# A change to a kernel

A Trainium2 kernel in Tile for eight cores. Each change is traced through the code before it is run; then its result is given, and at the end why.

## The inputs

From the reference program:

~~~python
kernel_name = 'mk_adj_resnorm_d1_adj_r2_4fe635'
_drawn_inputs = setup_float32
def setup_float32(seed: int=0):
    np.random.seed(seed)
    _w = jnp.asarray
    def _rec_inputs():
        import jax
        import jax.numpy as jnp
        _gk = jax.random.key(0)
        x = 7.22e-05 + 1 * jax.random.normal(jax.random.fold_in(_gk, 1), (32, 256, 256), jnp.float32)
        _a = jax.random.bernoulli(jax.random.fold_in(_gk, 2), 0.0625, (32, 256, 256))
        _a = jnp.logical_or(_a, jnp.swapaxes(_a, -1, -2))
        _a = jnp.logical_or(_a, jnp.eye(256, dtype=bool))
        _af = _a.astype(jnp.float32)
        _af = _af * jax.random.uniform(jax.random.fold_in(_gk, 3), (32, 256, 256), jnp.float32, 0.05, 1)
        adj = _af
        return (x, adj)
    x, adj = _rec_inputs()
    def _L0_gnn_setup():
        import jax, jax.numpy as jnp
        import numpy as np
        EMBED_DIM = 256
        NUM_HEADS = 8
        HEAD_DIM = EMBED_DIM // NUM_HEADS
        SCALE = HEAD_DIM ** (-0.5)
        B, S = (16, 512)
        key = jax.random.key(0)
        ks = jax.random.split(key, 12)
        init = lambda k, shape: jax.random.normal(k, shape, dtype=jnp.float32) * EMBED_DIM ** (-0.5)
        return {'x': jax.random.normal(ks[0], (B, S, EMBED_DIM), dtype=jnp.float32), 'adj_matrix': jax.random.uniform(ks[1], (B, S, S), dtype=jnp.float32), 'bond_matrix': jax.random.uniform(ks[2], (B, S, S), dtype=jnp.float32), 'Wq': init(ks[3], (EMBED_DIM, EMBED_DIM)), 'bq': jnp.zeros((EMBED_DIM,), jnp.float32), 'Wk': init(ks[4], (EMBED_DIM, EMBED_DIM)), 'bk': jnp.zeros((EMBED_DIM,), jnp.float32), 'Wv': init(ks[5], (EMBED_DIM, EMBED_DIM)), 'bv': jnp.zeros((EMBED_DIM,), jnp.float32), 'Wo': init(ks[6], (EMBED_DIM, EMBED_DIM)), 'bo': jnp.zeros((EMBED_DIM,), jnp.float32), 'seq_len': S}
    _L0_gnn_all = _L0_gnn_setup()
    _L0_gnn_in = {k: v for k, v in _L0_gnn_all.items() if k in ('Wq', 'bq', 'Wk', 'bk', 'Wv', 'bv', 'Wo', 'bo')}
    del _L0_gnn_all
    return {'x': x, 'adj': adj, 'L0_gnn_Wq': _L0_gnn_in['Wq'], 'L0_gnn_bq': _L0_gnn_in['bq'], 'L0_gnn_Wk': _L0_gnn_in['Wk'], 'L0_gnn_bk': _L0_gnn_in['bk'], 'L0_gnn_Wv': _L0_gnn_in['Wv'], 'L0_gnn_bv': _L0_gnn_in['bv'], 'L0_gnn_Wo': _L0_gnn_in['Wo'], 'L0_gnn_bo': _L0_gnn_in['bo']}
def setup_float32(seed=0):
    import zlib
    import numpy as np
    out = dict(_drawn_inputs(seed))
    spreads = {'L0_gnn_bq': (0.0, 0.457),
     'L0_gnn_bk': (0.0, 0.57),
     'L0_gnn_bv': (0.0, 0.1),
     'L0_gnn_bo': (0.0, 0.1)}
    factors = {}
    for name, (base, spread) in spreads.items():
        noise = np.random.default_rng([zlib.crc32(name.encode()), seed]).standard_normal(out[name].shape)
        drawn = base * np.exp(spread * noise) if base else spread * noise
        out[name] = jnp.asarray(drawn.astype(out[name].dtype))
    for name, factor in factors.items():
        out[name] = (out[name] * factor).astype(out[name].dtype)
    return out
def setup_inputs():
    return {k: jnp.asarray(v).astype(jnp.bfloat16) for k, v in setup_float32(0).items()}
~~~

## The kernel

This version passes the check below.

~~~python
from contextlib import ExitStack
from concourse import bass, mybir
from concourse.kernels.custom_comms.mesh import tile_mesh_allgather_device
from concourse.masks import make_identity
from concourse.replica_groups import (
    CoreAddress,
    get_dma_mask_from_physical,
    logical_to_physical_core_id,
)
BF16 = mybir.dt.bfloat16
F32 = mybir.dt.float32
AF = mybir.ActivationFunctionType
ALU = mybir.AluOpType
AX = mybir.AxisListType
POOL = mybir.EngineType.Pool
SP = mybir.EngineType.SP
B, S, E, H, D = 4, 256, 256, 8, 32
EPS = 1e-5
SCALE2 = 2.0 * D ** -0.5
CHIP = [list(range(8))]
SUM_FLOOR, SUM_CEIL = 1e-30, 1e30
CORES = ("core_a", "core_b", "hbm")
PLAN = """
Tw1 S01 cTw1:D S00 QK01 Q1 M01 eQK01:A S02 K1 M00 X01 S03 PBV eQ1:A V0 eK1:A M02 cBVP:A M03 S10 X02
QP1 X00 M10 cV0:A X03:m eQP1:A S13 QP0 S12 M13 M12 KP0 eKP0:D eQP0:A S11 X10 KP1 PV0 M11 eKP1:A V1
S20 X13:m N0 S22 WO cV1:A M20 T0 V2 cWO:A cT0:D PB X11:A cBO2:A cV2:A S21 M22 X12 X20 PV1 S23 V3 X22
R0 M21 C0 S31 X21:m st00:A N1 rs00:G M23 cV3:D T1 PV20 st01:A ev00:D ev01:A cT1:D X23:A R1 rs01:G C1
y00:A S30 N20 sh00 y01:A st10:A sh01 ev11:A T20 M31 cT20:A M30 ev10:A st11:A R20 PV21 C20 N21 st20:A
X31:m rs10:G S32 M32 S33 T21 R21 R31 X30 PV30 y10:G sh10 rs11:G ev20:A X32 y11:G M33a cT21:D sh11
C21 M33b R30 rc30 X33a cn30 rs20:G CA X33b st21:D rs21:A rca y20:G T30 CBa CB sh20 cT30:D ev21:D C30
cna ev30:D rcb cnb y21:A st30:A T31a rs30:A cT31a:D T31b cT31b:D C31a sh21 C31b y30:D st31:A sh30
rs31:A ev31:A y31:A sh31
"""
def input_shard_spec():
    return {"x": (CORES, None, None), "adj": (CORES, None, None)}
def route_to_rank0(arm):
    rank = arm.logical % 8
    me = logical_to_physical_core_id(arm.logical, 0)
    dst = logical_to_physical_core_id(arm.logical - rank, 0)
    to = CoreAddress.from_physical(dst)
    return rank, to.pnc, to.rid, get_dma_mask_from_physical(me, dst)
def arrivals_at_rank0(arm):
    dst = logical_to_physical_core_id(arm.logical, 0)
    return sum(
        get_dma_mask_from_physical(logical_to_physical_core_id(arm.logical + r, 0), dst).bit_count()
        for r in range(1, 8)
    )
def kernel(tc, ins, outs):
    nc = tc.nc
    x, adj, out = ins["x"], ins["adj"], outs[0]
    L = B - 1
    HALVED = (2, 3)
    with (
        tc.sbuf_pool(name="const", bufs=1) as const,
        tc.sbuf_pool(name="work", bufs=2) as work,
        tc.psum_pool(name="ps_s", bufs=2) as ps_s,
        tc.psum_pool(name="ps_m", bufs=3) as ps_m,
        tc.psum_pool(name="ps_c", bufs=1) as ps_c,
    ):
        wn = {k: const.tile([128, 2, E], BF16, name=f"wn_{k}") for k in "qko"}
        wTall = const.tile([128, 4, 2, E], BF16, name="wTall")
        wT = {k: wTall[:, i] for i, k in enumerate("qkvo")}
        bias = const.tile([128, 4, 2], BF16, name="bias")
        bvp = const.tile([128, 2], BF16, name="bvp")
        bo2 = const.tile([128, E], BF16, name="bo2")
        ones = const.tile([128, 128], BF16, name="ones")
        half = const.tile([128, 2], F32, name="half")
        eps = const.tile([128, 1], F32, name="eps")
        ident = const.tile([128, 128], BF16, name="ident")
        wop = const.tile([128, 2, E], BF16, name="wop")
        perm = const.tile([128, 2, 4, 2, D], BF16, name="perm")
        cent = const.tile([128, 2, E], BF16, name="cent")
        warm = const.tile([128, 256], BF16, name="warm")
        xT, aT = [
            [const.tile([128, 2, S], BF16, name=f"{n}T{b}")[:] for b in range(2)] for n in "xa"
        ]
        x23T, a23T = [const.tile([128, 2, 2 * S], BF16, name=f"{n}T23") for n in "xa"]
        for i in range(2):
            xT.append(x23T[:, :, i * S : (i + 1) * S])
            aT.append(a23T[:, :, i * S : (i + 1) * S])
        qk2 = [[const.tile([128, 2, S], BF16, name=f"qk23_{i}{g}") for g in range(2)] for i in range(2)]
        qk0 = [const.tile([128, S], BF16, name=f"qk0{i}") for i in range(2)]
        qk01 = const.tile([128, 2, S], BF16, name="qk01")
        qk1 = [const.tile([128, 2, S], BF16, name=f"qk1{i}") for i in range(2)]
        qT, kT = (
            [[qk0[i][:], qk01[:, i]], [qk1[i][:, g] for g in range(2)]]
            + [[qk2[i][g][:, n] for g in range(2)] for n in range(2)]
            for i in range(2)
        )
        va = [const.tile([128, 2, H, D + 1], BF16, name=f"va{b}") for b in range(B)]
        rall = const.tile([128, B, 2, H], F32, name="rall")
        yh = {(b, j): const.tile([128, E], BF16, name=f"yh{b}{j}") for b in range(B) for j in range(2)}
        landh = {(b, j): const.tile([128, 7, E], BF16, name=f"landh{b}{j}") for b in range(B) for j in range(2)}
        landings = [t[:] for t in landh.values()]
        safe = const.tile([128, 2], F32, name="safe")
        all_safe = const.tile([128, 8, 2], F32, name="all_safe")
        total = const.tile([128, 1], F32, name="total")
        verdict = const.tile([128, 1], mybir.dt.int32, name="verdict")
        ones32 = const.tile([128, 128], F32, name="ones32")
        ys = const.tile([128, B, 2, E], BF16, name="ys")
        every = const.tile([128, 8, B * 2 * E], BF16, name="every")
        def load_T(dst, src):
            nc.sync.dma_start_transpose(out=dst, in_=src)
        def load_w(k):
            nc.sync.dma_start(
                out=wn[k][:], in_=ins[f"L0_gnn_W{k}"][:, :].rearrange("(g p) e -> p g e", p=128)
            )
        def load_bias(i):
            src = ins[f"L0_gnn_b{'qkvo'[i]}"]
            nc.gpsimd.dma_start(out=bias[:, i], in_=src[:].rearrange("(g p) -> p g", p=128))
        nc.vector.memset(warm[:], 0.0)
        nc.scalar.preload_act_table_set("natural_log_exp_and_others")
        load_w("q")
        load_w("k")
        load_T(xT[0], x[0])
        load_T(aT[0], adj[0])
        load_T(xT[1], x[1])
        load_w("o")
        load_T(x23T[:], x[2:4].rearrange("b s e -> (b s) e"))
        load_T(wT["v"], ins["L0_gnn_Wv"][:, :])
        load_T(aT[1], adj[1])
        load_T(a23T[:], adj[2:4].rearrange("b s e -> (b s) e"))
        order = ExitStack()
        order.enter_context(tc.manual_schedule(engines={POOL}))
        make_identity(nc, ident[:])
        for i in range(4):
            load_bias(i)
        nc.vector.memset(ones[:], 1.0)
        nc.vector.memset(bo2[:], 0.0)
        nc.gpsimd.memset(half[:], -0.5)
        nc.gpsimd.memset(eps[:], EPS)
        for b in range(B):
            nc.gpsimd.memset(va[b][:, :, :, D : D + 1], 1.0)
        nc.gpsimd.memset(cent[:], -1.0 / E)
        for g in range(2):
            nc.gpsimd.tensor_scalar(
                cent[:, g, g * 128 : (g + 1) * 128], ident[:], -1.0 / E, None, op0=ALU.add
            )
        for g in range(2):
            nc.gpsimd.tensor_copy(
                wop[:, g].rearrange("p (r G d) -> p r G d", G=2, d=D),
                wn["o"][:, g].rearrange("p (G r d) -> p r G d", G=2, d=D),
            )
        nc.gpsimd.memset(ones32[:], 1.0)
        nc.gpsimd.memset(safe[:], 0.0)
        nc.gpsimd.memset(perm[:], 0.0)
        for g in range(2):
            nc.gpsimd.tensor_copy(perm[:, g, :, g], ident[:].rearrange("p (r d) -> p r d", d=D))
        def act_copy(o, i):
            nc.scalar.activation(o, i, AF.Copy)
        def dve_copy(o, i):
            nc.vector.tensor_copy(o, i)
        def transposes(p, src):
            for ec in range(2):
                for j in range(2):
                    nc.tensor.transpose(
                        p[:, ec, j * 128 : (j + 1) * 128], src[:, j, ec * 128 : (ec + 1) * 128], ident[:]
                    )
        def transpose_mm4(src):
            p = ps_m.tile([128, 2, 256], BF16, name="pt4", tag="m")
            transposes(p, src)
            return p
        def transpose4(dst, src, copy):
            copy(dst, transpose_mm4(src)[:])
        def transpose_w_mm(ks, g):
            p = ps_m.tile([128, len(ks), 2, 128], BF16, name="ptw", tag="m")
            for n, k in enumerate(ks):
                for ec in range(2):
                    nc.tensor.transpose(p[:, n, ec], wn[k][:, g, ec * 128 : (ec + 1) * 128], ident[:])
            return p
        def transpose_w_copy(ks, g, p, copy):
            i = "qkvo".index(ks[0])
            copy(wTall[:, i : i + len(ks), :, g * 128 : (g + 1) * 128], p[:])
        def transpose_w(ks, g, copy):
            transpose_w_copy(ks, g, transpose_w_mm(ks, g), copy)
        def proj_mm(which, b, g, p):
            for ec in range(2):
                nc.tensor.matmul(
                    p, wT[which][:, ec, g * 128 : (g + 1) * 128], xT[b][:, ec], start=ec == 0, stop=ec == 1
                )
        def biased_evac(dst, p, b, eng):
            if eng == "act":
                for n in range(2):
                    nc.scalar.activation(dst[:, n], p[:, n], AF.Identity, bias=b[:, n : n + 1])
            else:
                nc.vector.tensor_tensor(dst, p, b.unsqueeze(2).to_broadcast([128, 2, S]), op=ALU.add)
        def proj_qk_mm(which, b):
            p = ps_m.tile([128, 2, S], F32, name="pq", tag="m")
            for g in range(2):
                proj_mm(which, b, g, p[:, g])
            return p
        def proj_q0k0():
            pq = ps_m.tile([128, S], F32, name="pq0", tag="m")
            dummies(pq[:], 2)
            proj_mm("q", 0, 0, pq[:])
            pk = [
                ps_c.tile([128, 128], F32, name="pk0", tag="c"),
                ps_m.tile([128, 128], F32, name="pk1", tag="m"),
            ]
            cols = [slice(kc * 128, (kc + 1) * 128) for kc in range(2)]
            for p, c in zip(pk, cols):
                for ec in range(2):
                    nc.tensor.matmul(
                        p[:], wT["k"][:, ec, 0:128], xT[0][:, ec, c], start=ec == 0, stop=ec == 1
                    )
            nc.scalar.activation(qT[0][0], pq[:], AF.Identity, bias=bias[:, 0, 0:1])
            nc.vector.tensor_scalar(kT[0][0][:, cols[0]], pk[0][:], bias[:, 1, 0:1], None, op0=ALU.add)
            nc.scalar.activation(kT[0][0][:, cols[1]], pk[1][:], AF.Identity, bias=bias[:, 1, 0:1])
        def proj_qk_group_mm(b, g):
            p = ps_m.tile([128, 2, S], F32, name="pqk", tag="m")
            for i, k in enumerate("qk"):
                proj_mm(k, b, g, p[:, i])
            return p
        def proj_pair_mm(which, g):
            p = ps_m.tile([128, 2 * S], F32, name="pq2", tag="m")
            for ec in range(2):
                nc.tensor.matmul(
                    p[:], wT[which][:, ec, g * 128 : (g + 1) * 128], x23T[:, ec],
                    start=ec == 0, stop=ec == 1,
                )
            return p
        def proj_pair_evac(which, g, p, eng):
            i = "qk".index(which)
            dst, bp = qk2[i][g][:].rearrange("p b q -> p (b q)"), bias[:, i, g : g + 1]
            if eng == "act":
                nc.scalar.activation(dst, p[:], AF.Identity, bias=bp)
            else:
                nc.vector.tensor_scalar(dst, p[:], bp, None, op0=ALU.add)
        def proj_v_mm(b):
            p = ps_m.tile([128, 2, H, D], F32, name="pv", tag="m")
            for kc in range(2):
                for ec in range(2):
                    nc.tensor.matmul(
                        p[:, kc], xT[b][:, ec, kc * 128 : (kc + 1) * 128], wT["v"][:, ec],
                        start=ec == 0, stop=ec == 1,
                    )
            return p
        def prep_out_mm():
            p = ps_m.tile([128, 2, E], F32, name="pw", tag="m")
            for a in range(2):
                for g in range(2):
                    nc.tensor.matmul(
                        p[:, a], wop[:, g, a * 128 : (a + 1) * 128], cent[:, g], start=g == 0, stop=g == 1
                    )
            return p
        def prep_bias_rows_mm():
            p = ps_m.tile([128, 2], F32, name="pbv", tag="m")
            for a in range(2):
                for g in range(2):
                    nc.tensor.matmul(
                        p[:, a : a + 1], perm[:, g, 2 * a : 2 * a + 2].rearrange("p r G d -> p (r G d)"),
                        bias[:, 2, g : g + 1], start=g == 0, stop=g == 1,
                    )
            return p
        def prep_bias_mm():
            p = ps_m.tile([1, E], F32, name="pb", tag="m")
            for a in range(2):
                nc.tensor.matmul(p[:], bvp[:, a : a + 1], wT["o"][:, a], start=a == 0, stop=False)
            for g in range(2):
                nc.tensor.matmul(p[:], bias[:, 3, g : g + 1], cent[:, g], start=False, stop=g == 1)
            return p
        def unit_mm(b, u):
            if b not in HALVED:
                s = ps_s.tile([128, 2, 2, S], F32, name="s", tag="s")
                for kc in range(2):
                    for hh in range(2):
                        g, r = divmod(2 * u + hh, 4)
                        rw = slice(32 * r, 32 * r + 32)
                        nc.tensor.matmul(
                            s[:, hh, kc], kT[b][g][rw, kc * 128 : (kc + 1) * 128], qT[b][g][rw, :],
                            start=True, stop=True,
                        )
                return s
            j, a = divmod(u, 2)
            s = ps_s.tile([128, 2, 2, 2, 128], F32, name="s2", tag="s")
            for g in range(2):
                for kc in range(2):
                    for rr in range(2):
                        r = 2 * a + rr
                        rw = slice(32 * r, 32 * r + 32)
                        nc.tensor.matmul(
                            s[:, rr, g, kc], kT[b][g][rw, kc * 128 : (kc + 1) * 128],
                            qT[b][g][rw, j * 128 : (j + 1) * 128], start=True, stop=True,
                        )
            return s
        def parts(b, u):
            n = 2 if (b, u) == (L, 3) else 4
            return [slice(i, i + n) for i in range(0, 4, n)]
        def unit_mult(b, u, s, m, pieces):
            if b not in HALVED:
                nc.vector.tensor_tensor(
                    m, s[:], aT[b].unsqueeze(1).to_broadcast([128, 2, 2, S]), op=ALU.mult
                )
                return
            j, a = divmod(u, 2)
            for i in (parts(b, u)[k] for k in pieces):
                n = i.stop - i.start
                nc.vector.tensor_tensor(
                    m[:, i], s[:].rearrange("p r g k q -> p (r g) k q")[:, i],
                    aT[b][:, :, j * 128 : (j + 1) * 128].unsqueeze(1).to_broadcast([128, n, 2, 128]),
                    op=ALU.mult,
                )
        def unit_exp(b, u, m, pT, pieces):
            if b not in HALVED:
                nc.scalar.activation(pT[:, 2 * u : 2 * u + 2], m, AF.Exp, scale=SCALE2)
                return
            j, a = divmod(u, 2)
            for i in (parts(b, u)[k] for k in pieces):
                nc.scalar.activation(
                    pT[:, j, 4 * a + i.start : 4 * a + i.stop], m[:, i], AF.Exp, scale=SCALE2
                )
        def pv_tile(alt=False, n=H):
            if alt:
                return ps_m.tile([128, n, D + 1], F32, name="cm", tag="m")
            return ps_c.tile([128, n, D + 1], F32, name="c", tag="c")
        def flat(c):
            return c[:].rearrange("p h d -> p (h d)")[:, 0 : 32 * c.shape[1]]
        def pv_mm(b, j, pT, c, rows, base=0):
            for r in rows:
                for g in range(2):
                    h = 4 * g + r
                    for kc in range(2):
                        if b in HALVED:
                            lhs = pT[:, j, 2 * r + g, kc]
                        else:
                            lhs = pT[:, h, kc, j * 128 : (j + 1) * 128]
                        nc.tensor.matmul(
                            c[:, 2 * r + g - base], lhs, va[b][:, kc, h], start=kc == 0, stop=kc == 1
                        )
        def sums(bj, c, base):
            return rall[:, bj[0], bj[1], base : base + c.shape[1]].unsqueeze(2)
        def recip(bj, c, base=0):
            nc.vector.reciprocal(sums(bj, c, base), c[:, :, D : D + 1])
        def scale_heads(bj, c, o, base=0):
            nc.vector.tensor_tensor(
                o.rearrange("p (h d) -> p h d", d=D), c[:, :, 0:D],
                sums(bj, c, base).to_broadcast([128, c.shape[1], D]), op=ALU.mult,
            )
        def pv_norm(b, js, cs, outs, base=0):
            for j, c in zip(js, cs):
                recip((b, j), c, base)
            for j, c, o in zip(js, cs, outs):
                scale_heads((b, j), c, o, base)
        def ctx_T_mm(cns, blocks):
            pt = ps_m.tile([128, len(blocks), 128 * len(cns)], BF16, name="pt", tag="m")
            for i, cn in enumerate(cns):
                for k, a in enumerate(blocks):
                    nc.tensor.transpose(
                        pt[:, k, i * 128 : (i + 1) * 128], cn[:, a * 128 : (a + 1) * 128], ident[:]
                    )
            return pt
        def ctx_T_copy(pt, copy):
            cT = work.tile(list(pt.shape), BF16, name="cT", tag="cT", bufs=4)
            copy(cT[:], pt[:])
            return cT
        def ctx_T(cns, blocks, copy):
            return ctx_T_copy(ctx_T_mm(cns, blocks), copy)
        def dummies(dst, n):
            for _ in range(n):
                nc.tensor.matmul(dst, warm[:, 0:128], warm[:, 0 : dst.shape[1]], start=True, stop=True)
        def out_res(b, js, pool="m", dummy=0):
            if pool == "s":
                o = ps_s.tile([128, 4, E], F32, name="ol", tag="s")[:, 0 : len(js)]
            elif pool == "c":
                o = ps_c.tile([128, len(js), E], F32, name="oc", tag="c")
            else:
                o = ps_m.tile([128, len(js), E], F32, name="o", tag="m")
            dummies(o[:, 0], dummy)
            for i, j in enumerate(js):
                for ec in range(2):
                    nc.tensor.matmul(
                        o[:, i], xT[b][:, ec, j * 128 : (j + 1) * 128], cent[:, ec],
                        start=i + ec == 0, stop=False,
                    )
                nc.tensor.matmul(o[:, i], ones[:], bo2[:], start=False, stop=False)
            return o
        def out_ctx(o, cT, blocks=(0, 1), last=True):
            n = o.shape[1]
            for i in range(n):
                for k, a in enumerate(blocks):
                    nc.tensor.matmul(
                        o[:, i], cT[:, k, i * 128 : (i + 1) * 128], wT["o"][:, a],
                        start=False, stop=last and k == len(blocks) - 1 and i == n - 1,
                    )
        def stats_act(o):
            n = o.shape[1]
            sq = work.tile([128, E], F32, name="sqa", tag="sqa")
            ss = work.tile([128, n], F32, name="ssa", tag="ssa", bufs=4)
            for j in range(n):
                nc.scalar.activation(sq[:], o[:, j], AF.Square, accum_out=ss[:, j : j + 1])
            return ss
        def rstd_act(ss, scale):
            nc.scalar.activation(ss, ss, AF.Ln, scale=scale, bias=eps[:])
            nc.scalar.activation(ss, ss, AF.Exp, scale=-0.5)
        def count_safe():
            r = rall[:].rearrange("p b j h -> p (b j h)")
            lim = work.tile([128, B * 2 * H], F32, name="lim")
            ok = work.tile([128, B * 2 * H], F32, name="ok")
            nc.vector.tensor_scalar(lim[:], r, 1.0 / SUM_CEIL, 1.0 / SUM_FLOOR, op0=ALU.max, op1=ALU.min)
            nc.vector.tensor_tensor(ok[:], lim[:], r, op=ALU.is_equal)
            nc.vector.reduce_sum(safe[:, 0:1], ok[:], axis=AX.X)
        def load_verdict():
            p = ps_c.tile([128, 16], F32, name="pf", tag="c")
            nc.tensor.matmul(p[:], ones32[:], all_safe[:].rearrange("p r f -> p (r f)"), start=True, stop=True)
            nc.vector.reduce_sum(total[:], p[:], axis=AX.X)
            nc.vector.tensor_copy(verdict[:], total[:])
            return nc.values_load(verdict[0:1, 0:1])
        def attend_with_max(b):
            xs = work.tile([128, 2, E], BF16, name="xs", bufs=1)
            adjs = work.tile([128, 2, S], BF16, name="adjs", bufs=1)
            for t, src in ((xs, x), (adjs, adj)):
                nc.gpsimd.dma_start(out=t[:], in_=src[bass.ds(b, 1)].rearrange("b (j p) e -> p (b j) e", p=128))
            xT = work.tile([128, 2, S], BF16, name="xTx", bufs=1)
            transpose4(xT[:], xs, dve_copy)
            qk = [work.tile([128, 2, S], BF16, name=f"qkx{i}", bufs=1) for i in range(2)]
            vx = work.tile([128, 2, H, D + 1], BF16, name="vx", bufs=1)
            for i in range(2):
                for g in range(2):
                    p = ps_m.tile([128, S], F32, name="px", tag="m")
                    for ec in range(2):
                        nc.tensor.matmul(
                            p[:], wTall[:, i, ec, g * 128 : (g + 1) * 128], xT[:, ec], start=ec == 0, stop=ec == 1
                        )
                    nc.vector.tensor_scalar(qk[i][:, g], p[:], bias[:, i, g : g + 1], None, op0=ALU.add)
            p = ps_m.tile([128, 2, H, D], F32, name="pvx", tag="m")
            for kc in range(2):
                for ec in range(2):
                    nc.tensor.matmul(
                        p[:, kc], xT[:, ec, kc * 128 : (kc + 1) * 128], wT["v"][:, ec], start=ec == 0, stop=ec == 1
                    )
            dve_copy(vx[:, :, :, 0:D], p[:])
            nc.gpsimd.memset(vx[:, :, :, D : D + 1], 1.0)
            for j in range(2):
                c = ps_c.tile([128, H, D + 1], F32, name="cx", tag="c")
                for a in range(2):
                    s = ps_s.tile([128, 4, S], F32, name="sx", tag="s")
                    for n in range(4):
                        r, g = 2 * a + n // 2, n % 2
                        rw = slice(32 * r, 32 * r + 32)
                        nc.tensor.matmul(
                            s[:, n], qk[0][rw, g, j * 128 : (j + 1) * 128], qk[1][rw, g], start=True, stop=True
                        )
                    z = work.tile([128, 4, S], F32, name="zx", bufs=1)
                    top = work.tile([128, 4], F32, name="top", bufs=1)
                    e = work.tile([128, 4, S], BF16, name="ex", bufs=1)
                    nc.vector.tensor_tensor(
                        z[:], s[:], adjs[:, j].unsqueeze(1).to_broadcast([128, 4, S]), op=ALU.mult
                    )
                    nc.vector.reduce_max(top[:], z[:], axis=AX.X)
                    nc.vector.tensor_tensor(
                        z[:], z[:], top[:].unsqueeze(2).to_broadcast([128, 4, S]), op=ALU.subtract
                    )
                    nc.scalar.activation(e[:], z[:], AF.Exp, scale=SCALE2)
                    pt = ps_m.tile([128, 4, 2, 128], BF16, name="ptx", tag="m")
                    for n in range(4):
                        for kc in range(2):
                            nc.tensor.transpose(pt[:, n, kc], e[:, n, kc * 128 : (kc + 1) * 128], ident[:])
                    et = work.tile([128, 4, 2, 128], BF16, name="etx", bufs=1)
                    dve_copy(et[:], pt[:])
                    for n in range(4):
                        r, g = 2 * a + n // 2, n % 2
                        for kc in range(2):
                            nc.tensor.matmul(
                                c[:, 4 * a + n], et[:, n, kc], vx[:, kc, 4 * g + r], start=kc == 0, stop=kc == 1
                            )
                rs = work.tile([128, H, 1], F32, name="rsx", bufs=1)
                cn = work.tile([128, E], BF16, name="cnx", bufs=1)
                nc.vector.reciprocal(rs[:], c[:, :, D : D + 1])
                nc.vector.tensor_tensor(
                    cn[:].rearrange("p (h d) -> p h d", d=D), c[:, :, 0:D], rs[:].to_broadcast([128, H, D]),
                    op=ALU.mult,
                )
                cT = ctx_T([cn[:]], (0, 1), dve_copy)
                o = ps_m.tile([128, 1, E], F32, name="ox", tag="m")
                for ec in range(2):
                    nc.tensor.matmul(
                        o[:, 0], xT[:, ec, j * 128 : (j + 1) * 128], cent[:, ec], start=ec == 0, stop=False
                    )
                nc.tensor.matmul(o[:, 0], ones[:], bo2[:], start=False, stop=False)
                out_ctx(o, cT)
                ss = stats_act(o)
                rstd_act(ss[:], 1.0 / E)
                nc.scalar.activation(
                    ys[:, bass.ds(b, 1), j].rearrange("p b e -> p (b e)"), o[:, 0], AF.Copy, scale=ss[:]
                )
        def redo_with_max():
            with tc.For_i(0, B, 1) as b:
                attend_with_max(b)
            tile_mesh_allgather_device(
                tc, every[:], ys[:].rearrange("p b j e -> p (b j e)"),
                "R p f -> S p R f", replica_groups=CHIP,
            )
            nc.gpsimd.dma_start(
                out=out.rearrange("(r b) (j p) e -> p r (b j) e", b=B, p=128),
                in_=every[:].rearrange("p r (n e) -> p r n e", e=E),
            )
        with tc.collective(replica_groups=CHIP, shared_outs=[*landings, all_safe[:]], sems=17) as cc:
            ships, sent = [], []
            out_bj = out.rearrange("(r b) (j p) e -> b j p r e", b=B, p=128)
            def ship(src, mine, landing, theirs):
                sem = len(ships)
                sent.append((cc.sems[8 + sem], src))
                for arm in tc.SwitchCoreId([POOL, SP], n=128):
                    rank, pnc, rid, mask = route_to_rank0(arm)
                    if rank:
                        cc.remote_dma(
                            landing[:, rank - 1], src, remote_sem=cc.sems[sem],
                            pid=pnc, routing_id=rid, dma_engine_mask=mask,
                            local_sem=cc.sems[8 + sem],
                        )
                        if sem == 7:
                            for done, buf in sent:
                                cc.wait_inc(
                                    done, mask.bit_count(), acquire_for_writing=[buf], block_collective=True
                                )
                    else:
                        if not ships:
                            cc.wait_entry_barrier(synchronizes=landings)
                        nc.sync.dma_start(out=mine, in_=src)
                        cc.wait_inc(cc.sems[sem], arrivals_at_rank0(arm), acquire=[landing[:]])
                        for dst, part in theirs:
                            nc.sync.dma_start(out=dst, in_=part)
                ships.append(1)
            def ship_half(b, j):
                ship(
                    yh[b, j][:], out[b, j * 128 : (j + 1) * 128], landh[b, j],
                    [(out_bj[b, j][:, 1:8], landh[b, j][:])],
                )
            pTs = {}
            s_t, m_t = {}, {}
            t = {}
            cn = {
                (b, j): const.tile([128, E], BF16, name=f"cn{b}{j}") for b in range(B) for j in range(2)
            }
            def scores(b, u):
                s_t[b, u] = unit_mm(b, u)
            def masked(b, u, pieces=(0,)):
                if b not in pTs:
                    shape = [128, 2, H, 2, 128] if b in HALVED else [128, H, 2, S]
                    pTs[b] = work.tile(shape, BF16, name="pT", tag="pT")
                if (b, u) not in m_t:
                    pair = (b, u & ~1) in PAIRS
                    n, k = (8, 4) if pair else (4, 2)
                    shape = [128, n, 2, 128] if b in HALVED else [128, k, 2, S]
                    m = work.tile(shape, BF16, name="m", tag=f"m{n}", bufs=6 if pair else 2)
                    if pair:
                        m_t[b, u & ~1, "pair"] = m[:]
                        for i in range(2):
                            m_t[b, (u & ~1) + i] = m[:, i * n // 2 if b in HALVED else i * k // 2 :][
                                :, 0 : n // 2 if b in HALVED else k // 2
                            ]
                    else:
                        m_t[b, u] = m[:]
                unit_mult(b, u, s_t[b, u], m_t[b, u], pieces)
            def weights(b, u, pieces=(0,)):
                unit_exp(b, u, m_t[b, u], pTs[b], pieces)
            def weigh(b, u):
                if (b, u & ~1) not in PAIRS:
                    weights(b, u)
                elif u % 2:
                    dst = pTs[b][:, u // 2] if b in HALVED else pTs[b][:, 2 * u - 2 : 2 * u + 2]
                    nc.scalar.activation(dst, m_t[b, u & ~1, "pair"], AF.Exp, scale=SCALE2)
            def full_pv(b):
                t["PV", b] = [pv_tile(), pv_tile(alt=True)]
                for rows in ((0, 1), (2, 3)):
                    for j in range(2):
                        pv_mm(b, j, pTs[b], t["PV", b][j], rows)
            def full_norm(b):
                pv_norm(b, range(2), t["PV", b], [cn[b, j][:] for j in range(2)])
            def half_pv(b, j, alt=False, dummy=0):
                c = t["PV", b, j] = pv_tile(alt)
                dummies(flat(c), dummy)
                pv_mm(b, j, pTs[b], c, range(4))
            def quarter_pv(rows, base, dummy):
                c = t["PV", base] = pv_tile(alt=True, n=4)
                dummies(flat(c), dummy)
                pv_mm(L, 1, pTs[L], c, rows, base=base)
            def out_tile(b, j):
                return t["R", b][:, j] if b not in HALVED else t["R", b, j][:, 0]
            def stats(b, j, eng):
                o = out_tile(b, j)
                if eng == "act":
                    ss = work.tile([128, 1], F32, name="ss", tag="ss", bufs=8)
                    sq = work.tile([128, E], F32, name="sq", tag="sq")
                    nc.scalar.activation(sq[:], o, AF.Square, accum_out=ss[:])
                    t["ss", b, j] = (ss[:], 1.0 / E)
                else:
                    st = work.tile([128, 6], F32, name="st", tag="st")
                    mv = work.tile([128, 2], F32, name="mv", tag="ss", bufs=8)
                    nc.vector.bn_stats(st[:], o)
                    nc.vector.bn_aggr(mv[:], st[:])
                    t["ss", b, j] = (mv[:, 1:2], 1.0)
            def rstd(b, j, eng):
                ss, scale = t["ss", b, j]
                if eng == "act":
                    rstd_act(ss, scale)
                else:
                    nc.gpsimd.tensor_scalar(ss, ss, scale, EPS, op0=ALU.mult, op1=ALU.add)
                    nc.gpsimd.tensor_tensor(ss, ss, half[:, 0:1], op=ALU.pow)
            def evac(b, j, eng):
                if SCALED_BY[b, j] == "pool":
                    oc = t["ev", b, j] = work.tile([128, E], F32, name="oc", tag="oc", bufs=3)
                    copier(eng)(oc[:], out_tile(b, j))
            def scale(b, j, eng):
                ss = t["ss", b, j][0]
                if eng == "act":
                    nc.scalar.activation(yh[b, j][:], out_tile(b, j), AF.Copy, scale=ss)
                elif eng == "dve":
                    nc.vector.tensor_scalar(yh[b, j][:], out_tile(b, j), ss, None, op0=ALU.mult)
                else:
                    nc.gpsimd.tensor_tensor(
                        yh[b, j][:], t["ev", b, j][:], ss.to_broadcast([128, E]), op=ALU.mult
                    )
            def gather_batch(b, eng):
                oc = t["ev", b] = work.tile([128, 2, E], F32, name="ocb", bufs=1)
                copier(eng)(oc[:], t["R", b][:])
            def finish_batch(b):
                oc = t["ev", b]
                sq = work.tile([128, 2, E], F32, name="sqb", bufs=1)
                nc.gpsimd.tensor_tensor(sq[:], oc[:], oc[:], op=ALU.mult)
                n = E // 2
                while n:
                    nc.gpsimd.tensor_tensor(sq[:, :, 0:n], sq[:, :, 0:n], sq[:, :, n : 2 * n], op=ALU.add)
                    n //= 2
                ss = sq[:, :, 0]
                nc.gpsimd.tensor_scalar(ss, ss, 1.0 / E, EPS, op0=ALU.mult, op1=ALU.add)
                nc.gpsimd.tensor_tensor(ss, ss, half[:], op=ALU.pow)
                for j in range(2):
                    nc.gpsimd.tensor_tensor(
                        yh[b, j][:], oc[:, j], sq[:, j, 0:1].to_broadcast([128, E]), op=ALU.mult
                    )
            def put(key, value):
                t[key] = value
            def warmup(n):
                wp = ps_m.tile([128, 256], F32, name="wp", tag="m")
                dummies(wp[:], n)
            def copier(e):
                return act_copy if e == "act" else dve_copy
            do = {
                "Tw1": lambda e: put("Tw1", transpose_w_mm("qk", 1)),
                "cTw1": lambda e: transpose_w_copy("qk", 1, t["Tw1"], copier(e)),
                "QK01": lambda e: put("QK01", proj_qk_group_mm(0, 1)),
                "eQK01": lambda e: biased_evac(qk01[:], t["QK01"][:], bias[:, 0:2, 1], e),
                "PBV": lambda e: put("PBV", prep_bias_rows_mm()),
                "cBVP": lambda e: copier(e)(bvp[:], t["PBV"][:]),
                "WO": lambda e: put("WO", prep_out_mm()),
                "cWO": lambda e: copier(e)(wT["o"], t["WO"][:]),
                "PB": lambda e: put("PB", prep_bias_mm()),
                "cBO2": lambda e: copier(e)(bo2[0:1, :], t["PB"][:]),
                "M33a": lambda e: masked(L, 3, (0,)),
                "M33b": lambda e: masked(L, 3, (1,)),
                "X33a": lambda e: weights(L, 3, (0,)),
                "X33b": lambda e: weights(L, 3, (1,)),
                "PV30": lambda e: half_pv(L, 0, alt=True, dummy=3),
                "R30": lambda e: put(("R", L, 0), out_res(L, (0,), "s", dummy=2)),
                "R31": lambda e: put(("R", L, 1), out_res(L, (1,), "s", dummy=2)),
                "CA": lambda e: quarter_pv((0, 1), 0, 2),
                "CBa": lambda e: quarter_pv((2,), 4, 0),
                "CB": lambda e: pv_mm(L, 1, pTs[L], t["PV", 4], (3,), base=4),
                "rc30": lambda e: recip((L, 0), t["PV", L, 0]),
                "cn30": lambda e: scale_heads((L, 0), t["PV", L, 0], cn[L, 0][:]),
                "rca": lambda e: recip((L, 1), t["PV", 0]),
                "cna": lambda e: scale_heads((L, 1), t["PV", 0], cn[L, 1][:, 0:128]),
                "rcb": lambda e: recip((L, 1), t["PV", 4], 4),
                "cnb": lambda e: scale_heads((L, 1), t["PV", 4], cn[L, 1][:, 128:256], 4),
                "T31a": lambda e: put("T31a", ctx_T_mm([cn[L, 1][:]], (0,))),
                "T31b": lambda e: put("T31b", ctx_T_mm([cn[L, 1][:]], (1,))),
                "cT31a": lambda e: put("cT31a", ctx_T_copy(t["T31a"], copier(e))),
                "cT31b": lambda e: put("cT31b", ctx_T_copy(t["T31b"], copier(e))),
                "C31a": lambda e: out_ctx(t["R", L, 1], t["cT31a"], (0,), last=False),
                "C31b": lambda e: out_ctx(t["R", L, 1], t["cT31b"], (1,)),
            }
            for b in range(B):
                do[f"V{b}"] = lambda e, b=b: put(("V", b), proj_v_mm(b))
                do[f"cV{b}"] = lambda e, b=b: copier(e)(va[b][:, :, :, 0:D], t["V", b][:])
                for u in range(4):
                    do[f"S{b}{u}"] = lambda e, b=b, u=u: scores(b, u)
                    if (b, u) != (L, 3):
                        do[f"M{b}{u}"] = lambda e, b=b, u=u: masked(b, u)
                        do[f"X{b}{u}"] = lambda e, b=b, u=u: weigh(b, u)
            for k in "qk":
                w = k.upper()
                i = "qk".index(k)
                do[f"{w}1"] = lambda e, k=k: put((k, 1), proj_qk_mm(k, 1))
                do[f"e{w}1"] = lambda e, k=k, i=i: biased_evac(qk1[i][:], t[k, 1][:], bias[:, i], e)
                for g in range(2):
                    do[f"{w}P{g}"] = lambda e, k=k, g=g: put((k, "P", g), proj_pair_mm(k, g))
                    do[f"e{w}P{g}"] = lambda e, k=k, g=g: proj_pair_evac(k, g, t[k, "P", g], e)
            for b in range(2):
                do[f"PV{b}"] = lambda e, b=b: full_pv(b)
                do[f"N{b}"] = lambda e, b=b: full_norm(b)
                do[f"T{b}"] = lambda e, b=b: put(("T", b), ctx_T_mm([cn[b, j][:] for j in range(2)], (0, 1)))
                do[f"cT{b}"] = lambda e, b=b: put(("cT", b), ctx_T_copy(t["T", b], copier(e)))
                do[f"R{b}"] = lambda e, b=b: put(("R", b), out_res(b, (0, 1)))
                do[f"C{b}"] = lambda e, b=b: out_ctx(t["R", b], t["cT", b])
            for b in HALVED:
                for j in range(2):
                    i = (b, j)
                    if b != L:
                        do[f"PV{b}{j}"] = lambda e, i=i: half_pv(*i)
                        do[f"N{b}{j}"] = lambda e, i=i: pv_norm(i[0], (i[1],), (t[("PV", *i)],), (cn[i][:],))
                        do[f"R{b}{j}"] = lambda e, i=i: put(
                            ("R", *i), out_res(i[0], (i[1],), "mc"[i[1]], dummy=3 * i[1])
                        )
                    if i != (L, 1):
                        do[f"T{b}{j}"] = lambda e, i=i: put(("T", *i), ctx_T_mm([cn[i][:]], (0, 1)))
                        do[f"cT{b}{j}"] = lambda e, i=i: put(("cT", *i), ctx_T_copy(t[("T", *i)], copier(e)))
                        do[f"C{b}{j}"] = lambda e, i=i: out_ctx(t[("R", *i)], t[("cT", *i)])
            for b in range(2):
                do[f"evb{b}"] = lambda e, b=b: gather_batch(b, e)
                do[f"yb{b}"] = lambda e, b=b: finish_batch(b)
            for b in range(B):
                for j in range(2):
                    i = (b, j)
                    do[f"st{b}{j}"] = lambda e, i=i: stats(*i, e)
                    do[f"rs{b}{j}"] = lambda e, i=i: rstd(*i, e)
                    do[f"ev{b}{j}"] = lambda e, i=i: evac(*i, e)
                    do[f"y{b}{j}"] = lambda e, i=i: scale(*i, e)
                    do[f"sh{b}{j}"] = lambda e, i=i: ship_half(*i)
            with tc.manual_schedule(
                engines={mybir.EngineType.PE, mybir.EngineType.DVE, mybir.EngineType.Activation}
            ):
                warmup(10)
                transpose_w("q", 0, act_copy)
                transpose_w("k", 0, dve_copy)
                proj_q0k0()
                engines = {"A": "act", "D": "dve", "G": "pool", "m": "pair", "": None}
                steps = [(name, engines[e]) for name, _, e in (step.partition(":") for step in PLAN.split())]
                PAIRS = {(int(n[1]), int(n[2]) - 1) for n, e in steps if e == "pair"}
                SCALED_BY = {(b, j): dict(steps).get(f"y{b}{j}") for b in range(B) for j in range(2)}
                for name, eng in steps:
                    do[name](eng)
                count_safe()
            flag_sem = cc.sems[-1]
            inc = cc.remote_dma_broadcast_einops(
                all_safe[:], safe[:], remote_sem=flag_sem, repeat="R p f -> S p R f"
            )
            cc.wait_inc(flag_sem, inc, acquire=[all_safe[:]])
        order.close()
        verdict_value = load_verdict()
        with tc.If(verdict_value != 8 * 128 * B * 2 * H):
            redo_with_max()
~~~

## The check

Each version is built for the chip and then run in the instruction-level simulator with its race detector on. The run must end, and the outputs must be finite and agree with the reference within bounds. A version can fail by a data race, a semaphore race, a deadlock, NaN or inf, wrong values, a read of memory that it has not written, or a refusal by the build. The simulator fills memory that was never written with NaN and refuses most reads of bytes that still belong to an earlier tile. Tile gives a tile its slot at its first write; tiles of one tag take their slots in the order in which the code first writes them, while other ready work may be reordered; a deadlock over slots is found when the kernel is built.

## Change 1, to the kernel above

~~~diff
--- before.py
+++ after.py
@@ -21,15 +21,15 @@
 SUM_FLOOR, SUM_CEIL = 1e-30, 1e30
 CORES = ("core_a", "core_b", "hbm")
 PLAN = """
-Tw1 S01 cTw1:D S00 QK01 Q1 M01 eQK01:A S02 K1 M00 X01 S03 PBV eQ1:A V0 eK1:A M02 cBVP:A M03 S10 X02
-QP1 X00 M10 cV0:A X03:m eQP1:A S13 QP0 S12 M13 M12 KP0 eKP0:D eQP0:A S11 X10 KP1 PV0 M11 eKP1:A V1
-S20 X13:m N0 S22 WO cV1:A M20 T0 V2 cWO:A cT0:D PB X11:A cBO2:A cV2:A S21 M22 X12 X20 PV1 S23 V3 X22
-R0 M21 C0 S31 X21:m st00:A N1 rs00:G M23 cV3:D T1 PV20 st01:A ev00:D ev01:A cT1:D X23:A R1 rs01:G C1
-y00:A S30 N20 sh00 y01:A st10:A sh01 ev11:A T20 M31 cT20:A M30 ev10:A st11:A R20 PV21 C20 N21 st20:A
-X31:m rs10:G S32 M32 S33 T21 R21 R31 X30 PV30 y10:G sh10 rs11:G ev20:A X32 y11:G M33a cT21:D sh11
-C21 M33b R30 rc30 X33a cn30 rs20:G CA X33b st21:D rs21:A rca y20:G T30 CBa CB sh20 cT30:D ev21:D C30
-cna ev30:D rcb cnb y21:A st30:A T31a rs30:A cT31a:D T31b cT31b:D C31a sh21 C31b y30:D st31:A sh30
-rs31:A ev31:A y31:A sh31
+Tw1 S01 cTw1:D QK01 eQK01:A M01 S00 Q1 X01 eQ1:A M00 K1 S02 QP1 X00 S03 eK1:D M02 V2 eQP1:A KP1 M03
+cV2:A X02 eKP1:A S12 KP0 S13 M12 X03:m eKP0:D QP0 V0 cV0:A S11 eQP0:A M13 WO cWO:A S10 PBV M11 PV0
+M10 V1 X13:m S23 cBVP:A cV1:A N0 X11:m S22 PB cBO2:A X12 V3 T0 M23 cV3:A S21 M22 X22 cT0:A M21 X10
+PV1 S20 X23:m R0 C0 N1 T1 st00:A PV21 M20 rs00:G ev01:A cT1:D S32 ev00:A X20 st01:A N21 S33 R1 C1
+y00:D X21:m PV20 M33a rs01:G M32 sh00 N20 M33b S30 st10:A ev10:A T20 R20 cT20:D st11:A M30 C20
+ev11:A X33a X32 S31 X33b st20:A T21 M31 y01:G R21 ev20:A CA CBa CB cT21:D C21 X30 rcb sh01 X31:A R31
+rca cnb cna st21:D T31b rs10:G cT31b:D T31a y10:G rs21:A cT31a:D PV30 sh10 rs11:G rc30 ev21:D cn30
+y21:A C31a C31b y11:G T30 sh11 ev31:A st31:A R30 rs20:G y20:G cT30:D rs31:A C30 y31:A sh20 sh21
+st30:A ev30:D sh31 rs30:A y30:A sh30
 """
 def input_shard_spec():
     return {"x": (CORES, None, None), "adj": (CORES, None, None)}
~~~

### Trace

1. The diff has one hunk, the `PLAN` string, taken line by line.
 - Lines 1–2: reorder batch 0/1 projections; `eK1` moves A to D, and `V2`, `QP1`, `KP1` come early. Tags "m" (3 slots of one bank), "s" (2 slots of two banks); `qk1`, `qk2`, `va`.
 - Lines 3–4: `X11` becomes a pair (`X11:m`). Touches `pTs[1]`, tags "m8" and "m4", `bvp`, `bo2`, `wT["o"]`.
 - Lines 5–6: `X23:m` becomes a pair; `y00` goes to D, `cT0` to A, `cT20` to D. Touches tags "m", "c", "cT", "oc".
 - Lines 6–7: `X31` is no longer a pair; `y01` goes to G; `M33a M32 M33b M30` move ahead of `X33a X32 X33b`. Tag "m4", 2 slots.
 - Lines 8–11: tail reordered; `T31b` precedes `T31a`; `y21`, `y30` on A; ships end with `sh31 sh30`. Touches R30/R31 in "s", semaphores 6 and 7.

2. Completeness. Scores, masks and exponentials for all 16 units are present, with (3,3) split in a and b. V, cV, R, C, st, rs, y and sh occur for every batch or half, and both T31 pieces and copies are there. Each `t[...]` key is put before it is taken, for example `CBa` before `CB`, and `st21:D` before `rs21:A`. No Python lookup fails.

3. Pairs. `PAIRS` becomes (0,2), (1,2), (1,0), (2,2), (2,0). Does any exponential precede half its input? X03 follows M02 and M03; X13 follows M12 and M13; X11 follows M11 and M10; X23 follows M23 and M22; X21 follows M21 and M20. The even members are no-ops by `elif u % 2`. For X11, `pTs[b][:, 2 * u - 2 : 2 * u + 2]` is 0:4, four heads, matching a [128,4,2,256] tile. X31:A and X30 take `weights` singly, since (3,0) is no pair. "m8" serves five tiles in 6 slots, so it never waits.

4. Tag "s". S01 and S00 fill both slots. S02 follows M01 and M00. S12, S13 follow M02, M03. S11 follows M12; S10 follows M13; S23, S22 follow M11, M10. S21 follows M23; S20 follows M22 and M21; S32, S33 follow M20. S30 follows M32 and M33b; S31 finds only S30 before it, and M30 has come by then anyway. R31 follows M31, and R30 is then the second live tile. At no write are two older tiles unread in plan order.

5. Tag "m". At V2 the live tiles are QP1 and V2, since `eK1:D` precedes. KP1 follows `eQP1`. At V1 they are PBV, the alternate PV0 and V1: exactly three. PB follows `cBVP`, `cV1` and N0. V3 and T0 coexist, then `cV3`, `cT0` free them before PV1's alternate. R0 is read by st00, ev01, st01 and y00, all before T20. T20, R20 and R1 make three. `ev11` frees R1 before T21; `ev20` frees R20 before CA; T21, CA and CBa make three. T31b follows cnb and cna. PV30 follows `cT31a`. It closes.

6. Tag "c", one slot: PV0 is freed at N0 before PV1; N1 precedes PV21; N21 precedes PV20; N20 precedes R21; y21, the last read of R21, precedes `load_verdict`. Closed.

7. Tag "m4", 2 slots. First-write order is (0,1), (0,0), (3,3), (3,2), (3,0), (3,1). X01 and X00 precede M33a and M32. M30, however, is third while (3,3) and (3,2) are unread, and X33a, X32, X33b come later in the plan. Does M30 on VectorE block them? ScalarE's run up to X33b is st10, ev10, st11, ev11, X33a, X32, X33b. These need C1 (fed by `cT1:D`), M33a, M32 and M33b, all queued before M30. The `ev11` tile is the third "oc", so needs no wait. pT for batch 3 takes the slot freed by PV0 or PV1, both earlier. Nothing in that run needs VectorE after M30 or TensorE work that depends on M30, so whichever of the two slots is reused gets freed. The Trainium skill gives ScalarE its own instruction stream (the architecture page), so it advances while VectorE waits. M31 then follows X33b in the plan. No cycle.

8. "oc", 3 slots: ev01, ev10, ev11, ev20. The fourth needs y01 finished on GpSimd. Its queue is rs00, rs01, sh00, y01; sh00 needs `y00:D`, which needs rs00. None waits on ev20, and `y01:G` precedes `ev20:A`. On rank 0 `sh00` may delay y01 until other cores ship, but their sh00 needs nothing from later work there. Closed. ev00, ev21, ev30 and ev31 do nothing because `SCALED_BY` is not "pool" for them; the pool-scaled four each have an evacuation.

9. "cT" has 4 slots: cT0, cT1, cT20, cT21, cT31b, cT31a, cT30. C0 precedes the fifth write, C1 the sixth, C20 the seventh. "ss" has 8 slots for 8 tiles.

10. Producers. QP and KP need weight group 1 from `cTw1` and group 0 from the prelude. S12 needs eQ1 and eK1; S23 needs all four pair evacuations, and `eQP0` is the last, earlier. PB reads `bvp` and `wT["o"]`, after cBVP and cWO; R0 follows cBO2. PV21 reads half 1, units 2 and 3, after X23; PV20 follows X21. CA reads rows 0,1 from X32; CBa row 2 from X33a; CB row 3 from X33b. PV30 follows X30 and X31. T31b reads columns 128:256, from cnb.

11. New operands. `eK1:D` runs `nc.vector.tensor_tensor(dst, p, b.unsqueeze(2)...)`: one PSUM fp32 input, one SBUF bf16 broadcast, SBUF output; the skill's PSUM page permits one PSUM tensor input for VectorE. `y01:G` reads only SBUF `oc` and `ss`, so GpSimd never touches PSUM.

12. Accumulation of R31: `out_res` issues the start matmul after its dummies, then C31a with `last=False`, then C31b stops; other groups lie in other banks. R30 starts later in its own two-bank slot. st31 follows C31b. No group's bits are cleared midway.

13. Ships run 00, 01, 10, 11, 20, 21, 31, 30 on every core, so index 6 pairs with (3,1) and 7 with (3,0) on sender and rank 0 alike. Each follows its y. The final send waits on all eight entries of `sent`. Could rank 0 mix arrivals? Each ship has its own `cc.sems[sem]`, so no increment meets another wait.

14. Weighing: no fault was found. The riskiest access is M30 reusing an "m4" slot ahead of its readers in plan order, closed by `X33a X32 S31 X33b` depending only on earlier VectorE steps. The remaining doubt is a build that dislikes such look-ahead. The forecast is a pass.

Verdict before the run: it passes the check (chance of passing: 88 in 100).

### Result

The version passed the check.

## Why change 1 passed

A near version deadlocked:

~~~text
concourse.bass_interp.DeadlockException: Deadlock detected!
Tile qk01_136 (needed by I-269, InstActivation from kernel.py::184) is waiting for a slot of tag 'qk01' (without tag= or offset=, a tile's tag is its name) of pool 'const' (bufs=1); all of that tag's slots are held by qk01_135.
If the tiles on a line above must be live at the same time, raise bufs= for their tag or give some of them another tag.
Core 0, ins I-270, InstActivation from kernel.py::184 deadlocked waiting for instruction I-269, InstActivation from kernel.py::184 to start in instruction I-270
[cut]
~~~

From that version to this one:

~~~diff
--- before.py
+++ after.py
@@ -22,13 +22,13 @@
 CORES = ("core_a", "core_b", "hbm")
 PLAN = """
-Tw1 S01 cTw1:D QK01 eQK01:A K1 Q1 M01 S02 X01 eQ1:A WO eK1:D S03 KP0 M02 M03 S00 V0 M00 cWO:A X02
-eKP0:A cV0:A PBV cBVP:A S13 QP0 S10 M13 KP1 M10 X03:A eQP0:A eKP1:A X00 S12 QP1 S11 PB M12 PV0
-eQP1:A S23 V1 cBO2:A M11 S22 X13:m N0 cV1:A T0 M23 R0 cT0:D X10 S21 C0 X11:m X12 M22 st00:A st01:A
-V2 S20 PV1 X22 rs00:G rs01:G ev01:A M21 S30 M20 ev00:A y00:A sh00 X20 y01:A R1 cV2:A N1 S31 M30
-X23:A X21:m T1 cT1:D PV21 C1 N21 S32 sh01 st11:A M31 st10:A PV20 N20 ev11:A ev10:A V3 X30 T20 cV3:D
-cT20:D T21 S33 M32 M33a X31:m cT21:A R20 C20 rs11:G PV30 y11:G R21 sh11 C21 rc30 st20:A rs10:G y10:G
-R30 X32 M33b st21:A X33a ev20:A X33b sh10 rs20:G y20:D sh20 CA ev21:D R31 cn30 rs21:G T30 CBa rca
-cna cT30:D T31a CB C30 y21:A st30:A cT31a:D rs30:A ev30:A rcb y30:A cnb T31b cT31b:D sh21 C31a C31b
-st31:A ev31:A sh30 rs31:A y31:A sh31
+Tw1 S01 cTw1:D QK01 eQK01:A M01 S00 Q1 X01 eQ1:A M00 K1 S02 QP1 X00 S03 eK1:D M02 V2 eQP1:A KP1 M03
+cV2:A X02 eKP1:A S12 KP0 S13 M12 X03:m eKP0:D QP0 V0 cV0:A S11 eQP0:A M13 WO cWO:A S10 PBV M11 PV0
+M10 V1 X13:m S23 cBVP:A cV1:A N0 X11:m S22 PB cBO2:A X12 V3 T0 M23 cV3:A S21 M22 X22 cT0:A M21 X10
+PV1 S20 X23:m R0 C0 N1 T1 st00:A PV21 M20 rs00:G ev01:A cT1:D S32 ev00:A X20 st01:A N21 S33 R1 C1
+y00:D X21:m PV20 M33a rs01:G M32 sh00 N20 M33b S30 st10:A ev10:A T20 R20 cT20:D st11:A M30 C20
+ev11:A X33a X32 S31 X33b st20:A T21 M31 y01:G R21 ev20:A CA CBa CB cT21:D C21 X30 rcb sh01 X31:A R31
+rca cnb cna st21:D T31b rs10:G cT31b:D T31a y10:G rs21:A cT31a:D PV30 sh10 rs11:G rc30 ev21:D cn30
+y21:A C31a C31b y11:G T30 sh11 ev31:A st31:A R30 rs20:G y20:G cT30:D rs31:A C30 y31:A sh20 sh21
+st30:A ev30:D sh31 rs30:A y30:A sh30
 """
 def input_shard_spec():
~~~

The place where it could most easily have broken is one slot shared by two tiles. `qk0 = [const.tile([128, S], BF16, name=f"qk0{i}") for i in range(2)]` names its second tile qk01, and the next line makes another with `name="qk01"`. Pool `const` has `bufs=1`, and the message states that a tile's tag is its name. So `eQK01`, the first write of the second tile, must wait until every reader of `kT[0][0]` has finished. By `g, r = divmod(2 * u + hh, 4)`, those readers are S00 and S01.

In the near version, the TensorE order was `S01`, `QK01`, ..., `S02`, ..., `S03`, ..., `S00`. S02 reads group 1, which `eQK01` writes, so S00 sat behind S02, S02 behind `eQK01`, and `eQK01` behind S00. The message shows the ScalarE end: I-269 wants qk01_136 while qk01_135 holds the slot, and I-270, likely the second activation of `biased_evac`, waits for I-269.

Here `eQK01:A M01 S00 Q1 X01 eQ1:A M00 K1 S02` puts S00 ahead of S02 on TensorE. S00 needs only the earlier `proj_q0k0` results and the second "s" slot, nothing queued behind `eQK01` on ScalarE. The passing kernel was protected by `S00 QK01 Q1 M01 eQK01:A`.

The trace in hindsight. The forecast was right, but the trace never tested the deciding risk: no step mentions that `qk0[1]` and `qk01` share a tag. Step 10 traces S12 and S23 to their producers but not S02 to `eQK01`. Step 14's "riskiest access is M30" missed this shared slot; the "m4" argument in step 7 itself holds.

Step 1 is false in "Lines 8–11": the new `PLAN` has nine lines. It also puts `X23:m` and `cT0` under "Lines 5–6"; they stand in lines 4 and 3. `M33a M32 M33b M30`, put under "Lines 6–7", stand in line 5, and `T31b` and `T31a`, put under "Lines 8–11", in line 7.

Step 8's "may delay y01 until other cores ship" has no basis in the rank 0 `cc.wait_inc`, which executes nothing and holds no engine. Step 13's "The final send waits on all eight entries of `sent`" is false too: the eighth `cc.remote_dma` is issued first, and the `block_collective=True` waits written after it hold what this collective sends, signals or waits for later.

The pass settles the doubt about M30's look-ahead for this build; a chip run is not run.

To carry over. When a step plan is reordered, list tiles whose names, f-strings expanded, coincide in a one-slot pool. Then check that the first tile's last reader stands ahead, on its engine, of anything needing the second tile's write.
